# A change to a kernel

A Trainium2 kernel in Tile. Each change is traced through the code before it is run; then its result is given, and at the end why.

## The inputs

The reference program's inputs, by name, type and shape:

~~~text
x: float32 [8, 256, 512]
ctx_2048: float32 [8, 256, 512]
L0_xattn_Wq: float32 [512, 512]
L0_xattn_Wk: float32 [128, 512]
L0_xattn_Wv: float32 [128, 512]
L0_xattn_Wfc: float32 [512, 512]
L0_xattn_bfc: float32 [512]
L0_ffn_gate_weight: float32 [8, 512]
L0_ffn_gate_w: float32 [8, 352, 512]
L0_ffn_up_w: float32 [8, 352, 512]
L0_ffn_down_w: float32 [8, 512, 352]
L0_ffn_sh_gate_w: float32 [704, 512]
L0_ffn_sh_up_w: float32 [704, 512]
L0_ffn_sh_down_w: float32 [512, 704]
~~~

## The kernel

This version passes the check below.

~~~python
from contextlib import ExitStack
import concourse.bass as bass
import concourse.tile as tile
from concourse import mybir
from concourse.masks import make_identity
from concourse._compat import with_exitstack
F32 = mybir.dt.float32
I32 = mybir.dt.int32
ENG = mybir.EngineType
AF = mybir.ActivationFunctionType
ALU = mybir.AluOpType
AX = mybir.AxisListType
P = 128
B, S, D = 8, 256, 512
NT = B * S
NTT = NT // P
NC = D // P
QC = S // P
H, KVH, HD = 32, 8, 16
GH = H // KVH
NG = KVH // 4
KA = HD + 1
N_EXP, F = 8, 352
FS = 704
SCH = [(5, FS - 5 * P)] + [(k, P) for k in range(5)]
FCH = [(0, 128), (128, 128), (256, 96)]
TB = 512
NTB = NT // TB
TOP_K = 2
S_R = NT + P
N_TILE = TOP_K * NT // P - 1 + N_EXP
N_RUN = N_TILE - 2
N_PLAN = N_TILE - N_EXP
W = 528
W_ID = D + N_EXP
EPS = 1e-5
PSUM = bass.MemoryType.PSUM
LAG = 4
UNITS = 8
DEEP = 4
@with_exitstack
def xattn_ffn(
    ctx: ExitStack,
    tc: tile.TileContext,
    x: bass.AP,
    ctxT: bass.AP,
    wq: bass.AP,
    wkv: bass.AP,
    wfc: bass.AP,
    bfc: bass.AP,
    wgate: bass.AP,
    wsg: bass.AP,
    wsd: bass.AP,
    wgu: bass.AP,
    wd: bass.AP,
    out: bass.AP,
):
    nc = tc.nc
    ctx.enter_context(tc.manual_schedule(engines={ENG.PE, ENG.Activation, ENG.DVE, ENG.SP}))
    keep = ctx.enter_context(tc.tile_pool(name="keep", bufs=1))
    dram = ctx.enter_context(tc.tile_pool(name="dram", bufs=1, space=bass.MemoryType.DRAM))
    ps_m = ctx.enter_context(tc.tile_pool(name="ps_m", bufs=3, space=PSUM))
    right = ctx.enter_context(ExitStack())
    left = ctx.enter_context(ExitStack())
    ident = keep.tile([P, P], F32, name="ident")
    make_identity(nc, ident)
    t_exp = keep.tile([P, N_PLAN], I32, name="t_exp")
    t_row = keep.tile([P, N_PLAN], I32, name="t_row")
    t_one = keep.tile([P, N_PLAN, N_EXP], F32, name="t_one")
    t_all = keep.tile([P, 1], I32, name="t_all")
    t_end = keep.tile([P, N_EXP], I32, name="t_end")
    blank = dram.tile([P, W], F32, name="blank")
    rows = dram.tile([N_EXP * S_R + P, W], F32, name="rows")
    feed = Shared(right, tc, ps_m, wsg, wsd, out)
    tail = attention(
        left, tc, ps_m, feed, x, ctxT, wq, wkv, wfc, bfc, wgate, out, ident,
        rows, t_exp, t_row, t_one, t_all, t_end, blank,
    )
    left.close()
    routed(ctx, tc, ps_m, wgu, wd, ident, rows, t_exp, t_row, t_one, t_all, t_end, blank, out, tail, right)
class Shared:
    TOTAL = (11 + 2 * 3) * 1.72
    def __init__(self, ph, tc, ps_m, wsg, wsd, out):
        self.nc, self.ps_m, self.wsg, self.wsd, self.out = tc.nc, ps_m, wsg, wsd, out
        wp = ph.enter_context(tc.tile_pool(name="wsh", bufs=1, side="right"))
        self.sums = ph.enter_context(tc.tile_pool(name="sums", bufs=2, side="right"))
        act = ph.enter_context(tc.tile_pool(name="act", bufs=1, side="right"))
        self.work = ph.enter_context(tc.tile_pool(name="sg", bufs=2, side="right"))
        self.gu = {
            k: wp.tile([P, NC, 2 * n if n == P else P], F32, name=f"gu_w{k}") for k, n in SCH
        }
        self.down = wp.tile([P, len(SCH), D], F32, name="down")
        self.hT, self.acc = {}, {}
        self.act = act.tile([P, len(SCH), S], F32, name="act")
        self.nc.gpsimd.memset(self.act[SCH[0][1] :, SCH[0][0]], 0.0)
    def load(self):
        nc = self.nc
        for k, n in SCH:
            nc.sync.dma_start(self.gu[k], self.wsg[:, :, 2 * P * k : 2 * P * k + 2 * n])
            yield
        nc.sync.dma_start(self.down, self.wsd)
        yield
    def pieces(self, b):
        nc, ps_m = self.nc, self.ps_m
        hT = self.hT.pop(b)
        act = self.act
        for k, n in SCH:
            ps = ps_m.tile([P, 2, S], F32, tag="m", name=f"gu{b}_{k}")
            for i in range(2 if n == P else 1):
                for c in range(NC):
                    nc.tensor.matmul(
                        ps[:, i],
                        lhsT=self.gu[k][:, c, i * P : (i + 1) * P],
                        rhs=hT[:, c],
                        start=(c == 0),
                        stop=(c == NC - 1),
                    )
                if i == 0 and n == P:
                    yield 1.72, True, 0
            gate, up = ps[:n, 0], ps[:, 1] if n == P else ps[n:, 0]
            sg = self.work.tile([P, S], F32, tag="sg", name=f"sg{b}_{k}")
            nc.scalar.activation(sg[:n], gate, AF.Tanh, scale=0.5)
            nc.vector.scalar_tensor_tensor(sg[:n], sg[:n], 1.0, gate, ALU.add, ALU.mult)
            nc.vector.scalar_tensor_tensor(act[:n, k], sg[:n], 0.5, up, ALU.mult, ALU.mult)
            yield 1.72, False, 0
        acc = self.acc.pop(b)
        for q in range(QC):
            ps = ps_m.tile([P, D], F32, tag="m", name=f"o{b}_{q}")
            for i, (k, n) in enumerate(SCH):
                nc.tensor.matmul(
                    ps,
                    lhsT=act[:, k, q * P : (q + 1) * P],
                    rhs=self.down[:, k],
                    start=(i == 0),
                    stop=(i == len(SCH) - 1),
                )
                if i in (1, 3):
                    yield 1.72, True, 0
            nc.vector.tensor_add(acc[q], ps, acc[q])
            t0 = (b * QC + q) * P
            nc.sync.dma_start(self.out[t0 : t0 + P, :], acc[q])
            yield 1.72, False, 0
class Stage:
    def __init__(self, pieces, total, start, due, *after, urgent=False):
        self.pieces, self.total, self.start, self.due = pieces, total, start, due
        self.after, self.urgent = after, urgent
        self.cost, self.over, self.open, self.rest, self.free = 0.0, False, False, 0.0, False
    def step(self):
        piece = next(self.pieces, None)
        if piece is None:
            self.over, self.open, self.free = True, False, False
            return 0.0
        cost, self.open, self.rest, *free = piece
        self.free = bool(free)
        self.cost += cost
        return cost
    def may(self):
        return all(s.over for s in self.after)
    def ready(self):
        return self.rest <= 0 and self.may()
    def ahead(self, now):
        return self.cost / self.total - (now - self.start) / (self.due - self.start)
class Gate:
    over = False
class Others:
    def __init__(self):
        self.stages, self.open, self.cuts = [], [], 0
    def add(self, *stage, **kind):
        s = Stage(*stage, **kind)
        self.stages.append(s)
        return s
    def passed(self, cost, but=None):
        for s in self.stages:
            if s is not but:
                s.rest -= cost
    def step(self, s):
        if self.open and s is not self.open[-1]:
            if s.urgent and not self.open[-1].urgent and self.cuts < 2:
                self.cuts += 1
            else:
                s = self.open[-1]
        cost = s.step()
        self.passed(cost, s)
        if s in self.open:
            self.open.remove(s)
        if s.open:
            self.open.append(s)
        if not self.open:
            self.cuts = 0
        if s.over:
            self.stages.remove(s)
        return cost
    def free(self):
        for s in self.stages[:]:
            while s.free and s.ready():
                s.step()
                if s.over:
                    self.stages.remove(s)
    def fill(self, now, least, most, warm=None):
        done = 0.0
        while done < most:
            self.free()
            some = [s for s in self.stages if s.ready()]
            if some:
                s = min(some, key=lambda s: s.ahead(now))
                if done >= least and s.ahead(now) > 0:
                    break
                done += self.step(s)
            elif warm and done < least:
                warm()
                self.passed(0.44)
                done += 0.44
            else:
                break
        self.free()
    def finish(self, s):
        while not s.over:
            self.free()
            if s.over:
                break
            some = [t for t in self.stages if t.ready()]
            if s.ready():
                self.step(s)
            elif some:
                self.step(min(some, key=lambda t: t.ahead(t.due)))
            else:
                some = [t for t in self.stages if t.may()]
                t = min(some, key=lambda t: t.rest)
                self.passed(t.rest)
                self.step(t)
class Copies:
    def __init__(self, nc):
        self.by = {"ACT": nc.scalar.copy, "DVE": nc.vector.tensor_copy}
        self.free = "ACT"
    def __call__(self, dst, src):
        self.by[self.free](dst, src)
def alone(tc, dma):
    tc.declare_no_dep(dma, group="rows", reason="no two of them write the same row")
    tc.add_to_no_dep_group("rows", dma)
def routed(ctx, tc, ps_m, wgu, wd, ident, rows, t_exp, t_row, t_one, t_all, t_end, blank, out, tail, right):
    nc = tc.nc
    weights = ctx.enter_context(tc.tile_pool(name="weights", bufs=1, reuse_waits="tile"))
    early = ctx.enter_context(tc.tile_pool(name="early", bufs=2, reuse_waits="tile"))
    ps_g = ctx.enter_context(tc.tile_pool(name="ps_g", bufs=2, space=PSUM, reuse_waits="tile"))
    ps_y = ctx.enter_context(tc.tile_pool(name="ps_y", bufs=1, space=PSUM, reuse_waits="tile"))
    wgu_all = weights.tile([P, N_EXP, NC, 2 * F], F32, name="wgu_all")
    wd_all = weights.tile([P, N_EXP, len(FCH), D], F32, name="wd_all")
    because = "worked out on the chip, at most N_EXP - 1 and N_EXP * S_R"
    def value(table, i, engine, top):
        return nc.values_load(
            table[0:1, i : i + 1],
            engines=(engine,),
            min_val=0,
            max_val=top,
            skip_runtime_bounds_check_because=because,
        )
    def up_weights(e):
        nc.sync.dma_start(wgu_all[:, e], wgu[e])
    def down_weights(e):
        nc.sync.dma_start(wd_all[:, e], wd[e])
    xs, xTs, acts, aTs, exps, w1s, ids = {}, {}, {}, {}, {}, {}, {}
    def load(i):
        first = i * S_R if i < N_EXP else value(t_row, i - N_EXP, ENG.SP, N_EXP * S_R)
        xs[i] = early.tile([P, W], F32, tag="xs", bufs=3, name=f"xs{i}")
        nc.sync.dma_start(xs[i], rows[bass.ds(first, P), :])
    def turn(i):
        row = xs.pop(i)
        ps = ps_m.tile([P, NC, P], F32, tag="m", name=f"rx{i}")
        for c in range(NC):
            nc.tensor.transpose(ps[:, c], row[:, c * P : (c + 1) * P], ident)
        xTs[i] = early.tile([P, NC, P], F32, tag="xT", name=f"rxT{i}")
        nc.scalar.copy(xTs[i], ps)
        w1s[i] = early.tile([P, 1], F32, tag="w1", bufs=5, name=f"rw1_{i}")
        if i < N_EXP:
            nc.vector.tensor_copy(w1s[i], row[:, D + i : D + i + 1])
        else:
            wt = early.tile([P, N_EXP], F32, tag="wt", name=f"rw{i}")
            nc.vector.tensor_mul(wt, row[:, D : D + N_EXP], t_one[:, i - N_EXP])
            nc.vector.tensor_reduce(w1s[i], wt, AX.X, ALU.add)
        ids[i] = early.tile([P, 1], I32, tag="id", bufs=6, name=f"rid{i}")
        nc.vector.tensor_copy(ids[i], row[:, W_ID : W_ID + 1].bitcast(I32))
    def up(i):
        e = exps[i] = i if i < N_EXP else value(t_exp, i - N_EXP, ENG.PE, N_EXP - 1)
        gu = [ps_g.tile([P, F], F32, tag=f"g{k}", name=f"rg{i}_{k}") for k in range(2)]
        xT = xTs.pop(i)
        for k in range(2):
            for c in range(NC):
                w = wgu_all[:, bass.ds(e, 1), c, k * F : (k + 1) * F]
                nc.tensor.matmul(
                    gu[k],
                    lhsT=xT[:, c],
                    rhs=w.rearrange("p o f -> p (o f)"),
                    start=(c == 0),
                    stop=(c == NC - 1),
                )
        sg = work.tile([P, F], F32, tag="sg", name=f"rsg{i}")
        nc.scalar.activation(sg, gu[0], AF.Silu)
        acts[i] = work.tile([P, F], F32, tag="act", name=f"ract{i}")
        nc.vector.tensor_mul(acts[i], gu[1], sg)
    def turn_act(i):
        a = acts.pop(i)
        ps = ps_m.tile([P, len(FCH), P], F32, tag="m", name=f"ra{i}")
        for fc, (f0, fn) in enumerate(FCH):
            nc.tensor.transpose(ps[:fn, fc], a[:, f0 : f0 + fn], ident)
        aT = aTs[i] = work.tile([P, len(FCH), P], F32, tag="aT", name=f"raT{i}")
        nc.vector.tensor_copy(aT[:, :2], ps[:, :2])
        nc.vector.tensor_copy(aT[: FCH[2][1], 2], ps[: FCH[2][1], 2])
    def down(i):
        e = exps.pop(i)
        o = ps_y.tile([P, D], F32, tag="y", name=f"ro{i}")
        aT = aTs.pop(i)
        for fc, (_, fn) in enumerate(FCH):
            w = wd_all[:fn, bass.ds(e, 1), fc]
            nc.tensor.matmul(
                o,
                lhsT=aT[:fn, fc],
                rhs=w.rearrange("p o d -> p (o d)"),
                start=(fc == 0),
                stop=(fc == len(FCH) - 1),
            )
        y = work.tile([P, D], F32, tag="y", bufs=3, name=f"ry{i}")
        nc.vector.tensor_scalar(y, o, w1s.pop(i), None, ALU.mult)
        nc.gpsimd.indirect_dma_start(
            out=out,
            out_offset=bass.IndirectOffsetOnAxis(ap=ids.pop(i), axis=0),
            in_=y,
            in_offset=None,
            compute_op=ALU.add,
        )
    up_weights(0)
    down_weights(0)
    for i in range(3):
        load(i)
    for e in (1, 2):
        up_weights(e)
        down_weights(e)
    for e in range(N_EXP):
        to = value(t_end, e, ENG.SP, N_EXP * S_R)
        alone(tc, nc.sync.dma_start(rows[bass.ds(to, P), :], blank).ins)
    while tail.cost < 0.8 * tail.total:
        tail.step()
    turn(0)
    while not tail.over:
        tail.step()
    right.close()
    work = ctx.enter_context(
        tc.tile_pool(name="rwork", bufs=2, side="right", reuse_waits="tile")
    )
    def run(tiles):
        a, n = tiles[0], tiles[-1] + 1
        for i in range(a, n + 1):
            if a + 3 <= i + 2 < n:
                load(i + 2)
            if i + 3 < N_EXP:
                up_weights(i + 3)
                down_weights(i + 3)
            if i + 1 < n:
                turn(i + 1)
            if i < n:
                up(i)
            if a < i:
                down(i - 1)
            if i < n:
                turn_act(i)
    run(range(N_RUN))
    filled = nc.values_load(
        t_all[0:1, 0:1],
        min_val=0,
        max_val=N_PLAN,
        skip_runtime_bounds_check_because=because,
    )
    with tc.If(filled > N_RUN - N_EXP):
        for i in range(N_RUN, min(N_RUN + 3, N_TILE)):
            load(i)
        turn(N_RUN)
        run(range(N_RUN, N_TILE))
def attention(
    ph, tc, ps_m, feed, x, ctxT, wq, wkv, wfc, bfc, wgate, out, ident,
    rows, t_exp, t_row, t_one, t_all, t_end, blank,
):
    nc = tc.nc
    cp = ph.enter_context(tc.tile_pool(name="aconst", bufs=1))
    p1 = ph.enter_context(tc.tile_pool(name="p1", bufs=1))
    p2 = ph.enter_context(tc.tile_pool(name="p2", bufs=2))
    p3 = ph.enter_context(tc.tile_pool(name="p3", bufs=DEEP))
    small = ph.enter_context(tc.tile_pool(name="small", bufs=2))
    late = ph.enter_context(tc.tile_pool(name="late", bufs=1))
    ps_s = ph.enter_context(tc.tile_pool(name="ps_s", bufs=1, space=PSUM))
    ps_av = ph.enter_context(tc.tile_pool(name="ps_av", bufs=1, space=PSUM))
    nc.scalar.preload_act_table_set("exp_and_others")
    before = late.tile([P, P], F32, name="before")
    ones = late.tile([P, P], F32, name="ones")
    nc.gpsimd.memset(ones, 1.0)
    nc.gpsimd.affine_select(
        out=before,
        in_=ones,
        compare_op=ALU.is_gt,
        fill=0.0,
        base=0,
        pattern=[[1, P]],
        channel_multiplier=-1,
    )
    numbers = late.tile([P, N_EXP + NTT], I32, name="numbers")
    nc.gpsimd.iota(numbers[:, :N_EXP], pattern=[[S_R, N_EXP]], base=0, channel_multiplier=0)
    nc.gpsimd.iota(numbers[:, N_EXP:], pattern=[[P, NTT]], base=0, channel_multiplier=1)
    first = late.tile([P, N_EXP], F32, name="first")
    nc.vector.tensor_copy(first, numbers[:, :N_EXP])
    count = late.tile([P, N_EXP], F32, name="count")
    nc.gpsimd.memset(count, 0.0)
    empty = late.tile([P, W], F32, name="empty")
    nc.gpsimd.memset(empty, 0.0)
    nc.gpsimd.iota(
        empty[:, W_ID : W_ID + 1].bitcast(I32), pattern=[[0, 1]], base=NT, channel_multiplier=1
    )
    mhalf = late.tile([P, QC], F32, name="mhalf")
    nc.gpsimd.memset(mhalf, -0.5)
    lower = late.tile([P, N_EXP, N_EXP], F32, name="lower")
    nc.gpsimd.memset(lower, 1.0)
    nc.gpsimd.affine_select(
        out=lower,
        in_=lower,
        compare_op=ALU.is_gt,
        fill=0.0,
        base=0,
        pattern=[[1, N_EXP], [-1, N_EXP]],
        channel_multiplier=0,
    )
    nms = {}
    vs = [cp.tile([P, QC, KVH, 32], F32, name=f"v{i}") for i in range(DEEP)]
    for i, t in enumerate(vs):
        (nc.gpsimd if i else nc.vector).memset(t, 1.0)
    kTs = [cp.tile([P, NG, S], F32, name=f"kT{i}") for i in range(DEEP)]
    for i, t in enumerate(kTs):
        (nc.gpsimd if i else nc.vector).memset(t, 1.0)
    def load_tiles(pool, b, key, bufs):
        tiles = []
        for q in range(QC):
            t = pool.tile([P, D], F32, tag=f"{key}{q}", bufs=bufs, name=f"{key}{b}_{q}")
            nc.sync.dma_start(t, x[(b * QC + q) * P : (b * QC + q + 1) * P, :])
            tiles.append(t)
        return tiles
    def load_batch(b):
        xt = load_tiles(p2, b, "x", 2)
        cT = p2.tile([P, NC, S], F32, tag="cT", name=f"cT{b}")
        nc.sync.dma_start(cT, ctxT[b])
        return xt, cT
    loaded = {0: load_batch(0)}
    wkv_sb = cp.tile([P, NC, 2 * KVH * HD], F32, name="wkv_sb")
    nc.scalar.dma_start(wkv_sb, wkv)
    wq_sb = cp.tile([P, NC, D], F32, name="wq_sb")
    nc.sync.dma_start(wq_sb, wq)
    loaded[1] = load_batch(1)
    bfc_sb = cp.tile([P, D], F32, name="bfc_sb")
    wg_sb = cp.tile([P, NC, 32], F32, name="wg_sb")
    nc.gpsimd.memset(wg_sb, 0.0)
    chunks = cp.tile([P, N_EXP], F32, name="chunks")
    nc.gpsimd.memset(chunks, 0.0)
    for c in range(NC):
        nc.gpsimd.affine_select(
            out=chunks,
            in_=chunks,
            compare_op=ALU.not_equal,
            fill=1.0,
            base=-32 * c,
            pattern=[[-1, N_EXP]],
            channel_multiplier=1,
        )
    wfc_sb = cp.tile([P, NC, D], F32, name="wfc_sb")
    def moments(mv, tile_, q, key):
        st = small.tile([P, 6], F32, tag="st", name=f"st{key}_{q}")
        nc.vector.bn_stats(st, tile_)
        nc.vector.bn_aggr(mv[:, q], st)
    def deviation(mv, b, key):
        rstd = small.tile([P, QC], F32, tag=f"rstd{key}", name=f"rstd{key}{b}")
        nc.vector.tensor_scalar(rstd, mv[:, :, 1], EPS, None, ALU.add)
        nc.gpsimd.tensor_tensor(rstd, rstd, mhalf, ALU.pow)
        return rstd
    def centred(dst, src, mv, rstd, q):
        nc.vector.tensor_scalar(
            dst, src, mv[:, q, 0:1], rstd[:, q : q + 1], ALU.subtract, ALU.mult
        )
    def transposed(row, dst, name):
        ps = ps_m.tile([P, NC, P], F32, tag="m", name=name)
        for c in range(NC):
            nc.tensor.transpose(ps[:, c], row[:, c * P : (c + 1) * P], ident)
        copy(dst, ps)
    copy = Copies(nc)
    qTs, os_, to_route = {}, {}, {}
    def project(b):
        xt, cT = loaded.pop(b)
        mv = small.tile([P, QC, 2], F32, tag="mva", name=f"mva{b}")
        for q in range(QC):
            moments(mv, xt[q], q, f"a{b}")
        rstd = deviation(mv, b, "a")
        yield 0, False, 2.0, True
        for q in range(QC):
            centred(xt[q], xt[q], mv, rstd, q)
        yield 0, False, 0
        v, kT = vs[b % DEEP], kTs[b % DEEP]
        ps = ps_m.tile([P, 2 * S], F32, tag="m", name=f"pkv{b}")
        for c in range(NC):
            nc.tensor.matmul(
                ps[:, :S],
                lhsT=wkv_sb[:, c, : KVH * HD],
                rhs=cT[:, c],
                start=(c == 0),
                stop=(c == NC - 1),
            )
        yield 1.72, True, 0
        for kc in range(QC):
            for c in range(NC):
                nc.tensor.matmul(
                    ps[:, S + kc * P : S + (kc + 1) * P],
                    lhsT=cT[:, c, kc * P : (kc + 1) * P],
                    rhs=wkv_sb[:, c, KVH * HD :],
                    start=(c == 0),
                    stop=(c == NC - 1),
                )
        k = p1.tile([P, S], F32, tag="k", name=f"k{b}")
        copy(k, ps[:, :S])
        copy(
            v[:, :, :, :HD], ps[:, S:].rearrange("p (q g d) -> p q g d", q=QC, d=HD)
        )
        for g in range(KVH):
            G, r = divmod(g, 4)
            dma = nc.scalar if b == 0 and G else nc.sync
            dma.dma_start(kT[32 * r : 32 * r + HD, G], k[g * HD : (g + 1) * HD])
        yield 1.72, False, 0
        xT = p1.tile([P, NC, S], F32, tag="xT", name=f"xT{b}")
        for q in range(QC):
            transposed(xt[q], xT[:, :, q * P : (q + 1) * P], f"tx{b}_{q}")
            yield 0.44, False, 0.8
        if b + 2 < B:
            loaded[b + 2] = load_batch(b + 2)
        qT = qTs[b] = p3.tile([P, NG, GH, S], F32, tag="qT", name=f"qT{b}")
        q = p1.tile([P, NG, 2, S], F32, tag="q", name=f"q{b}")
        for G in range(NG):
            ps = ps_m.tile([P, 2, S], F32, tag="m", name=f"pq{b}_{G}")
            for i in range(2):
                part = slice((2 * G + i) * P, (2 * G + i + 1) * P)
                for c in range(NC):
                    nc.tensor.matmul(
                        ps[:, i],
                        lhsT=wq_sb[:, c, part],
                        rhs=xT[:, c],
                        start=(c == 0),
                        stop=(c == NC - 1),
                    )
                if i == 0:
                    yield 1.72, True, 0
            copy(q[:, G], ps)
            done = slice(G, G + 1) if b == 0 else slice(0, NG if G == NG - 1 else 0)
            for i in range(2):
                for r in range(4):
                    if done.stop:
                        (nc.scalar if b == 0 and i else nc.sync).dma_start(
                            qT[32 * r : 32 * r + HD, done, i::2],
                            q[(4 * i + r) * HD : (4 * i + r + 1) * HD, done],
                        )
            yield 1.72, False, 0
    def unit(k):
        b, k = divmod(k, UNITS)
        G, k = divmod(k, UNITS // NG)
        return b, G, k // QC * 2, k % QC
    def maxima(k):
        b, G, j0, qc = unit(k)
        qT, kT = qTs[b], kTs[b % DEEP]
        ps = ps_s.tile([P, 4, 2, S], F32, tag="s", name=f"s1_{b}_{G}_{qc}_{j0}")
        for j in range(2):
            for r in range(4):
                band = slice(32 * r, 32 * r + HD)
                nc.tensor.matmul(
                    ps[:, r, j],
                    lhsT=qT[band, G, j0 + j, qc * P : (qc + 1) * P],
                    rhs=kT[band, G],
                    start=True,
                    stop=True,
                )
        if qc == 0:
            nms[b, G, j0] = small.tile([P, QC, 4, 2], F32, tag="nm", bufs=3, name=f"nm{b}_{G}_{j0}")
        nc.vector.tensor_reduce(nms[b, G, j0][:, qc], ps, AX.X, ALU.max, negate=True)
    def place(k):
        b, G, j0, _ = unit(k)
        nm = nms.pop((b, G, j0))
        ps = ps_m.tile([P, S], F32, tag="m", name=f"tn{b}_{G}_{j0}")
        for qc in range(QC):
            nc.tensor.transpose(
                ps[: 2 * 4, qc * P : (qc + 1) * P], nm[:, qc].rearrange("p r j -> p (r j)"), ident
            )
        row = small.tile([2 * 4, S], F32, tag="nmT", bufs=1, name=f"nmT{b}_{G}_{j0}")
        nc.scalar.copy(row, ps[: 2 * 4])
        under = qTs[b].rearrange("(r x) g j s -> r x g j s", x=32)[:, HD, G, j0 : j0 + 2]
        nc.scalar.dma_start(under, row)
    def weights(k):
        b, G, j0, kc = unit(k)
        if k % UNITS == 0:
            os_[b] = p2.tile([P, NC, S], F32, tag="o", name=f"o{b}")
        qT, kT = qTs[b], kTs[b % DEEP]
        ps = ps_s.tile([P, 4, 2, S], F32, tag="s", name=f"s2_{b}_{G}_{kc}_{j0}")
        for r in range(4):
            band = slice(32 * r, 32 * r + KA)
            nc.tensor.matmul(
                ps[:, r],
                lhsT=kT[band, G, kc * P : (kc + 1) * P],
                rhs=qT[band, G, j0 : j0 + 2],
                start=True,
                stop=True,
            )
        ex = p2.tile([P, 4, 2, S], F32, tag="ex", name=f"ex{b}_{G}_{kc}_{j0}")
        nc.scalar.activation(ex, ps, AF.Exp, scale=HD**-0.5)
        return ex
    avs = {}
    def values(k, ex):
        b, G, j0, kc = unit(k)
        if kc == 0:
            avs[k] = ps_av.tile([P, 2, S], F32, tag="av", name=f"av{b}_{G}_{j0}")
        av = avs[k - kc]
        for r in range(4):
            nc.tensor.matmul(
                av[32 * r : 32 * r + 32],
                lhsT=vs[b % DEEP][:, kc, 4 * G + r],
                rhs=ex[:, r],
                start=(kc == 0),
                stop=(kc == QC - 1),
            )
        if kc == QC - 1:
            divide(b, G, j0, avs.pop(k - kc))
    def divide(b, G, j0, av):
        turned = p2.tile([P, 2, S // 32, 32], F32, tag="avt", name=f"avt{b}_{G}_{j0}")
        nc.vector.transpose(
            turned.rearrange("p j a m -> p (j a m)"), av.rearrange("p j s -> p (j s)")
        )
        rec = small.tile([P, 2, S // 32, 1], F32, tag="rec", name=f"rec{b}_{G}_{j0}")
        nc.vector.reciprocal(rec, turned[:, :, :, HD : HD + 1])
        both = p2.tile([P, S // 32, 2, HD], F32, tag="both", name=f"both{b}_{G}_{j0}")
        nc.vector.tensor_mul(
            both.rearrange("p a j d -> p j a d"),
            turned[:, :, :, :HD],
            rec.to_broadcast([P, 2, S // 32, HD]),
        )
        nc.vector.transpose(
            os_[b][:, G * 2 + j0 // 2], both.rearrange("p a j d -> p (a j d)")
        )
    def close(b):
        acc = feed.acc[b] = load_tiles(feed.sums, b, "acc", 2)
        for q in range(QC):
            nc.gpsimd.tensor_add(acc[q], acc[q], bfc_sb)
        o = os_.pop(b)
        yield 0, False, 2.4
        mv = small.tile([P, QC, 2], F32, tag="mvf", name=f"mvf{b}")
        for qc in range(QC):
            ps = ps_m.tile([P, D], F32, tag="m", name=f"fc{b}_{qc}")
            for c in range(NC):
                nc.tensor.matmul(
                    ps,
                    lhsT=o[:, c, qc * P : (qc + 1) * P],
                    rhs=wfc_sb[:, c],
                    start=(c == 0),
                    stop=(c == NC - 1),
                )
                if c == 1:
                    yield 1.72, True, 0
            nc.vector.tensor_add(acc[qc], ps, acc[qc])
            moments(mv, acc[qc], qc, f"f{b}")
            if qc == 0:
                yield 1.72, False, 0
        rstd = deviation(mv, b, "f")
        yield 1.72, False, 2.6, True
        n_rows = []
        for qc in range(QC):
            n = small.tile([P, W], F32, tag="row", bufs=4, name=f"lnf{b}_{qc}")
            centred(n[:, :D], acc[qc], mv, rstd, qc)
            n_rows.append(n)
        yield 0, False, 1.6
        hT = feed.hT[b] = feed.sums.tile([P, NC, S], F32, tag="hT", name=f"hT{b}")
        for qc, n in enumerate(n_rows):
            transposed(n, hT[:, :, qc * P : (qc + 1) * P], f"th{b}_{qc}")
            yield 0.44, False, 1.0
        to_route[b] = hT, n_rows
    def ranks(s, n, name):
        shape = [P, QC, n, n]
        mine, other = s.unsqueeze(3).to_broadcast(shape), s.unsqueeze(2).to_broadcast(shape)
        gt = small.tile(shape, F32, tag=f"gt{n}", bufs=1, name=f"gt{name}")
        nc.vector.tensor_tensor(gt, other, mine, ALU.is_gt)
        eq = small.tile(shape, F32, tag=f"eq{n}", bufs=1, name=f"eq{name}")
        nc.vector.tensor_tensor(eq, other, mine, ALU.is_equal)
        nc.vector.tensor_mul(eq, eq, lower[:, :n, :n].unsqueeze(1).to_broadcast(shape))
        nc.vector.tensor_add(gt, gt, eq)
        rank = small.tile([P, QC, n], F32, tag=f"rank{n}", bufs=2, name=f"rank{name}")
        nc.vector.tensor_reduce(rank, gt, AX.X, ALU.add)
        return rank
    def router(b, rest):
        hT, n_rows = to_route.pop(b)
        ps = ps_m.tile([P, S], F32, tag="m", name=f"lc{b}")
        for c in range(NC):
            nc.tensor.matmul(
                ps[32 * c : 32 * c + 32], lhsT=wg_sb[:, c], rhs=hT[:, c], start=True, stop=True
            )
        parts = small.tile([P, S], F32, tag="parts", bufs=1, name=f"parts{b}")
        copy(parts, ps)
        yield 0.6, False, 1.2
        ps = ps_m.tile([P, QC, N_EXP], F32, tag="m", name=f"lg{b}")
        for qc in range(QC):
            nc.tensor.matmul(
                ps[:, qc],
                lhsT=parts[:, qc * P : (qc + 1) * P],
                rhs=chunks,
                start=True,
                stop=True,
            )
        shape = [P, QC, N_EXP]
        top = small.tile([P, QC, 1], F32, tag="top", name=f"top{b}")
        nc.vector.tensor_reduce(top, ps, AX.X, ALU.max)
        s = small.tile(shape, F32, tag="score", name=f"score{b}")
        nc.vector.tensor_tensor(s, ps, top.to_broadcast(shape), ALU.subtract)
        nc.scalar.activation(s, s, AF.Exp)
        yield 0.45, False, 1.5 + rest, True
        total = small.tile([P, QC, 1], F32, tag="total", name=f"total{b}")
        nc.vector.tensor_reduce(total, s, AX.X, ALU.add)
        nc.vector.reciprocal(total, total)
        nc.vector.tensor_mul(s, s, total.to_broadcast(shape))
        pairs = s.rearrange("p q (g e) -> p q g e", e=2)
        best = small.tile([P, QC, 4], F32, tag="best", name=f"best{b}")
        nc.vector.tensor_reduce(best, pairs, AX.X, ALU.max)
        yield 0, False, rest, True
        gr = ranks(best, 4, f"g{b}")
        yield 0, False, rest, True
        gm = small.tile([P, QC, 4], F32, tag="gm", name=f"gm{b}")
        nc.vector.tensor_scalar(gm, gr, 2.0, None, ALU.is_lt)
        nc.vector.tensor_mul(pairs, pairs, gm.unsqueeze(3).to_broadcast([P, QC, 4, 2]))
        yield 0, False, rest, True
        er = ranks(s, N_EXP, f"e{b}")
        sel = small.tile(shape, F32, tag="sel", name=f"sel{b}")
        nc.vector.tensor_scalar(sel, er, float(TOP_K), None, ALU.is_lt)
        nc.vector.tensor_mul(s, s, sel)
        yield 0, False, 3.0
        pos = ps_m.tile([P, 2, QC, N_EXP], F32, tag="m", name=f"pos{b}")
        flat = sel.rearrange("p q e -> p (q e)")
        for k, m in enumerate((before, ones)):
            nc.tensor.matmul(
                pos[:, k].rearrange("p q e -> p (q e)"), lhsT=m, rhs=flat, start=True, stop=True
            )
        place = small.tile(shape, F32, tag="place", name=f"place{b}")
        for qc in range(QC):
            nc.vector.tensor_add(place[:, qc], count, first)
            nc.vector.tensor_add(place[:, qc], place[:, qc], pos[:, 0, qc])
            nc.vector.tensor_add(count, count, pos[:, 1, qc])
        yield 0.9, False, rest, True
        for qc in range(QC):
            tt = b * QC + qc
            nc.vector.tensor_copy(n_rows[qc][:, D : D + N_EXP], s[:, qc])
            nc.gpsimd.tensor_copy(
                n_rows[qc][:, W_ID : W_ID + 1].bitcast(I32),
                numbers[:, N_EXP + tt : N_EXP + tt + 1],
            )
            nc.gpsimd.memset(n_rows[qc][:, W_ID + 1 :], 0.0)
        for k in range(TOP_K):
            mine = small.tile(shape, F32, tag="mine", name=f"mine{b}_{k}")
            nc.vector.scalar_tensor_tensor(mine, er, float(k), place, ALU.is_equal, ALU.mult)
            at = small.tile([P, QC, 1], F32, tag="at", name=f"at{b}_{k}")
            nc.vector.tensor_reduce(at, mine, AX.X, ALU.add)
            idx = small.tile([P, QC, 1], I32, tag="idx", bufs=4, name=f"idx{b}_{k}")
            nc.vector.tensor_copy(idx, at)
            for qc in range(QC):
                send(n_rows[qc], idx[:, qc])
            yield 0, False, rest, True
    def send(row, idx):
        dma = nc.gpsimd.indirect_dma_start(
            out=rows,
            out_offset=bass.IndirectOffsetOnAxis(ap=idx, axis=0),
            in_=row,
            in_offset=None,
        ).ins
        alone(tc, dma)
    def plan():
        behind = late.tile([P, N_EXP], F32, name="behind")
        nc.vector.tensor_add(behind, count, first)
        nc.vector.tensor_copy(t_end, behind)
        n16 = late.tile([P, NTT], F32, name="n16")
        nc.vector.tensor_copy(n16, numbers[:, N_EXP:])
        nc.vector.tensor_scalar(n16, n16, n16[:, 0:1], float(P), ALU.subtract, ALU.add)
        yield 0, False, 0, True
        shape = [P, N_EXP, NTT]
        more = late.tile(shape, F32, name="more")
        nc.vector.tensor_tensor(
            more,
            count.unsqueeze(2).to_broadcast(shape),
            n16.unsqueeze(1).to_broadcast(shape),
            ALU.is_gt,
        )
        tiles = late.tile([P, N_EXP], F32, name="tiles")
        nc.vector.tensor_reduce(tiles, more, AX.X, ALU.add)
        shape = [P, N_EXP, N_EXP]
        upto = late.tile(shape, F32, name="upto")
        nc.vector.tensor_mul(upto, lower, tiles.unsqueeze(1).to_broadcast(shape))
        start = late.tile([P, N_EXP], F32, name="start")
        nc.vector.tensor_reduce(start, upto, AX.X, ALU.add)
        end = late.tile([P, N_EXP], F32, name="end")
        nc.vector.tensor_add(end, start, tiles)
        yield 0, False, 0, True
        nt_i = late.tile([P, N_PLAN], I32, name="nt_i")
        nc.gpsimd.iota(nt_i, pattern=[[1, N_PLAN]], base=0, channel_multiplier=0)
        n_t = late.tile([P, N_PLAN], F32, name="n_t")
        nc.vector.tensor_copy(n_t, nt_i)
        shape = [P, N_PLAN, N_EXP]
        mine = n_t.unsqueeze(2).to_broadcast(shape)
        here = small.tile([P, W], F32, tag="row", bufs=4, name="here")
        here = here[:, : N_PLAN * N_EXP].rearrange("p (t e) -> p t e", e=N_EXP)
        nc.vector.tensor_tensor(here, mine, end.unsqueeze(1).to_broadcast(shape), ALU.is_ge)
        e_t = late.tile([P, N_PLAN], F32, name="e_t")
        nc.vector.tensor_reduce(e_t, here, AX.X, ALU.add)
        nc.vector.tensor_tensor(t_one, mine, start.unsqueeze(1).to_broadcast(shape), ALU.is_ge)
        nc.vector.tensor_sub(t_one, t_one, here)
        yield 0, False, 0, True
        base = late.tile([P, N_EXP], F32, name="base")
        nc.vector.scalar_tensor_tensor(base, start, float(-P), first, ALU.mult, ALU.add)
        nc.vector.tensor_mul(here, t_one, base.unsqueeze(1).to_broadcast(shape))
        row = late.tile([P, N_PLAN], F32, name="row")
        nc.vector.tensor_reduce(row, here, AX.X, ALU.add)
        nc.vector.scalar_tensor_tensor(row, n_t, float(P), row, ALU.mult, ALU.add)
        nc.vector.tensor_scalar(row, row, float(P), None, ALU.add)
        no = late.tile([P, N_PLAN], F32, name="no")
        nc.vector.tensor_scalar(no, e_t, N_EXP - 0.5, None, ALU.is_gt)
        rest = late.tile([P, N_PLAN], F32, name="rest")
        nc.vector.tensor_scalar(rest, row, -1.0, float(N_EXP * S_R), ALU.mult, ALU.add)
        nc.vector.tensor_mul(rest, rest, no)
        nc.vector.tensor_add(row, row, rest)
        nc.vector.tensor_copy(t_row, row)
        nc.vector.tensor_sub(e_t, e_t, no)
        nc.vector.tensor_copy(t_exp, e_t)
        nc.vector.tensor_copy(t_all, end[:, N_EXP - 1 :])
        yield 0, False, 0.0
    PROJECT = 6 * 1.72 + 2 * 0.44
    CLOSE = 2 * (0.44 + 2 * 1.72)
    ROUTER = 0.6 + 0.45 + 0.9
    def warm():
        ps = ps_m.tile([P, NC, P], F32, tag="m", name="warm")
        for c in range(2):
            nc.tensor.matmul(ps[:, c], lhsT=ident, rhs=ident, start=True, stop=True)
    n = B * UNITS
    order = [("max", k) for k in range(LAG)]
    for k in range(UNITS):
        order += [("max", k + LAG)] if k + LAG < UNITS else []
        order.append(("exp", k))
    order += [("max", k + UNITS) for k in range(LAG)]
    for k in range(UNITS, n):
        order += [("max", k + LAG)] if k + LAG < n else []
        order.append(("exp", k))
    others = Others()
    for _ in range(8):
        warm()
    projected = [others.add(project(0), PROJECT, 0, 1)]
    others.finish(projected[0])
    gates = {}
    for b in range(1, B):
        start = -LAG if b < DEEP else UNITS * b - 5.5 * LAG
        projected.append(
            others.add(project(b), PROJECT, start, UNITS * b - 1.5 * LAG, projected[-1])
        )
        if b >= DEEP:
            gates[b] = Gate()
            projected[b].after += (gates[b],)
    shared, routers, ex, now = [], [], {}, -LAG
    to_place, to_sum = [], []
    def beside():
        for k in to_sum if len(to_sum) == QC else ():
            values(k, ex.pop(k))
            others.passed(1.0)
            b, k = divmod(k, UNITS)
            if k == UNITS - 1:
                closed(b)
            if k % QC == QC - 1:
                to_sum.clear()
        for k in to_place:
            place(k)
            others.passed(0.22)
        to_place.clear()
    def closed(b):
        end = UNITS * (b + 1)
        if b + DEEP in gates:
            gates[b + DEEP].over = True
        cl = others.add(close(b), CLOSE, end, end + 4.5, *shared[-2:-1], urgent=b == B - 1)
        routers.append(
            others.add(
                router(b, 1.0 if b < B - 2 else 0.0),
                ROUTER,
                end + 4,
                end + 11,
                cl,
                *routers[-1:],
                urgent=b == B - 1,
            )
        )
        shared.append(
            others.add(feed.pieces(b), feed.TOTAL, end + 6, end + 16.5, cl, *shared[-1:])
        )
    def transfers():
        nc.sync.dma_start(wfc_sb, wfc)
        yield
        nc.sync.dma_start(bfc_sb, bfc.partition_broadcast(P))
        nc.sync.dma_start(wg_sb[:, :, :N_EXP], wgate)
        yield
        yield from feed.load()
        nc.sync.dma_start(out[NT:, :], empty[:, :D])
        nc.sync.dma_start(rows[N_EXP * S_R :, :], empty)
        nc.sync.dma_start(blank, empty)
        yield
        nc.sync.dma_start(
            rows[: N_EXP * S_R].rearrange("(e s) w -> s e w", s=S_R)[:P],
            empty.unsqueeze(1).to_broadcast([P, N_EXP, W]),
        )
    loads = transfers()
    others.fill(-LAG, 2.0, 2.0, warm)
    for i, (what, k) in enumerate(order):
        dull = warm if i < 44 else None
        if what == "max":
            if k % UNITS == 0:
                others.finish(projected[k // UNITS])
            copy.free = "ACT"
            maxima(k)
            others.passed(1.0)
            gap = 2.9
            work = 1.0 * (len(to_sum) == QC) * QC
            beside()
            if k % QC == QC - 1:
                to_place.append(k)
            most = 4.6
        else:
            copy.free = "DVE"
            now = k
            ex[k] = weights(k)
            others.passed(1.1)
            gap = 2.2
            work = 1.0 * (len(to_sum) == QC) * QC + 0.44 * len(to_place)
            beside()
            to_sum.append(k)
            most = 4.3 if k + LAG < n else 6.0
        others.fill(now, gap - work, most - work, dull)
        if i >= 2:
            next(loads, None)
    copy.free = "ACT"
    beside()
    others.finish(routers[-1].after[0])
    others.finish(routers[-1])
    others.finish(others.add(plan(), 1.0, 0, 1))
    for s in shared[:-1]:
        others.finish(s)
    return shared[-1]
def kernel(**inputs):
    import numpy as np
    import concourse.bacc as bacc
    from concourse.bass_utils import run_bass_kernel_spmd
    a = {k: np.asarray(v) for k, v in inputs.items()}
    def chunked(w):
        return w.T.reshape(NC, P, -1).transpose(1, 0, 2)
    def up(w):
        return w.reshape(-1, F, D).transpose(0, 2, 1).reshape(-1, NC, P, F).transpose(0, 2, 1, 3)
    def down(w):
        t = np.zeros((w.shape[0], len(FCH) * P, D), w.dtype)
        t[:, :F] = w
        return t.reshape(-1, len(FCH), P, D).transpose(0, 2, 1, 3)
    def shared_up(gate, up):
        parts = []
        for k, n in sorted(SCH):
            parts += [chunked(w[k * P : k * P + n]) for w in (gate, up)]
        return np.concatenate(parts, axis=2)
    def shared_down(w):
        t = np.zeros((len(SCH) * P, D), w.dtype)
        t[:FS] = w.T
        return t.reshape(len(SCH), P, D).transpose(1, 0, 2)
    arrays = {
        "x": a["x"].reshape(NT, D),
        "ctxT": a["ctx_2048"].transpose(0, 2, 1).reshape(B, NC, P, S).transpose(0, 2, 1, 3),
        "wq": chunked(a["L0_xattn_Wq"])
        .reshape(P, NC, NG, 4, 2, 2, HD)
        .transpose(0, 1, 2, 4, 5, 3, 6)
        .reshape(P, NC, D),
        "wkv": np.concatenate([chunked(a["L0_xattn_Wk"]), chunked(a["L0_xattn_Wv"])], axis=2),
        "wfc": np.ascontiguousarray(a["L0_xattn_Wfc"].T)
        .reshape(NG, 4, 2, 2, HD, D)
        .transpose(1, 3, 4, 0, 2, 5)
        .reshape(P, NC, D),
        "bfc": a["L0_xattn_bfc"],
        "wgate": chunked(a["L0_ffn_gate_weight"]),
        "wsg": shared_up(a["L0_ffn_sh_gate_w"], a["L0_ffn_sh_up_w"]),
        "wsd": shared_down(a["L0_ffn_sh_down_w"]),
        "wgu": np.concatenate([up(a["L0_ffn_gate_w"]), up(a["L0_ffn_up_w"])], axis=3),
        "wd": down(a["L0_ffn_down_w"].transpose(0, 2, 1)),
    }
    arrays = {k: np.ascontiguousarray(v) for k, v in arrays.items()}
    nc = bacc.Bacc("TRN2", target_bir_lowering=False, num_devices=1)
    args = [nc.dram_tensor(k, v.shape, F32, kind="ExternalInput").ap() for k, v in arrays.items()]
    args.append(nc.dram_tensor("y", (NT + P, D), F32, kind="ExternalOutput").ap())
    with tile.TileContext(nc) as tc:
        xattn_ffn(tc, *args)
    r = run_bass_kernel_spmd(nc, [arrays], core_ids=[0])
    return r.results[0]["y"][:NT].reshape(B, S, D)
~~~

## The check

Each version is built for the chip and then run in the instruction-level simulator with its race detector on. The run must end, and the outputs must be finite and agree with the reference within bounds. A version can fail by a data race, a semaphore race, a deadlock, NaN or inf, wrong values, a read of memory that it has not written, or a refusal by the build. The simulator fills memory that was never written with NaN and refuses most reads of bytes that still belong to an earlier tile. Tile gives a tile its slot at its first write; tiles of one tag take their slots in the order in which the code first writes them, while other ready work may be reordered; a deadlock over slots is found when the kernel is built.

## Change 1, to the kernel above

~~~diff
--- before.py
+++ after.py
@@ -37,7 +37,7 @@
 PSUM = bass.MemoryType.PSUM
 LAG = 4
 UNITS = 8
-DEEP = 4
+DEEP = 5
 @with_exitstack
 def xattn_ffn(
     ctx: ExitStack,
@@ -407,7 +407,7 @@
     nc.vector.tensor_copy(first, numbers[:, :N_EXP])
     count = late.tile([P, N_EXP], F32, name="count")
     nc.gpsimd.memset(count, 0.0)
-    empty = late.tile([P, W], F32, name="empty")
+    empty = small.tile([P, W], F32, tag="row", bufs=4, name="empty")
     nc.gpsimd.memset(empty, 0.0)
     nc.gpsimd.iota(
         empty[:, W_ID : W_ID + 1].bitcast(I32), pattern=[[0, 1]], base=NT, channel_multiplier=1
@@ -435,12 +435,15 @@
     def load_tiles(pool, b, key, bufs):
         tiles = []
         for q in range(QC):
-            t = pool.tile([P, D], F32, tag=f"{key}{q}", bufs=bufs, name=f"{key}{b}_{q}")
+            if pool:
+                t = pool.tile([P, D], F32, tag=f"{key}{q}", bufs=bufs, name=f"{key}{b}_{q}")
+            else:
+                t = feed.down[:, q]
             nc.sync.dma_start(t, x[(b * QC + q) * P : (b * QC + q + 1) * P, :])
             tiles.append(t)
         return tiles
     def load_batch(b):
-        xt = load_tiles(p2, b, "x", 2)
+        xt = load_tiles(None if b == 1 else p2, b, "x", 1)
         cT = p2.tile([P, NC, S], F32, tag="cT", name=f"cT{b}")
         nc.sync.dma_start(cT, ctxT[b])
         return xt, cT
@@ -521,17 +524,23 @@
         copy(
             v[:, :, :, :HD], ps[:, S:].rearrange("p (q g d) -> p q g d", q=QC, d=HD)
         )
-        for g in range(KVH):
-            G, r = divmod(g, 4)
-            dma = nc.scalar if b == 0 and G else nc.sync
-            dma.dma_start(kT[32 * r : 32 * r + HD, G], k[g * HD : (g + 1) * HD])
+        def put(G, dma):
+            for r in range(4):
+                g = 4 * G + r
+                dma.dma_start(kT[32 * r : 32 * r + HD, G], k[g * HD : (g + 1) * HD])
+        put(0, nc.sync)
+        if b > 0:
+            put(1, nc.sync)
         yield 1.72, False, 0
         xT = p1.tile([P, NC, S], F32, tag="xT", name=f"xT{b}")
         for q in range(QC):
             transposed(xt[q], xT[:, :, q * P : (q + 1) * P], f"tx{b}_{q}")
             yield 0.44, False, 0.8
-        if b + 2 < B:
-            loaded[b + 2] = load_batch(b + 2)
+        if b == 0:
+            put(1, nc.scalar)
+        nxt = b + 1 if b > 0 else 2
+        if nxt < B and nxt not in loaded and b != 1:
+            loaded[nxt] = load_batch(nxt)
         qT = qTs[b] = p3.tile([P, NG, GH, S], F32, tag="qT", name=f"qT{b}")
         q = p1.tile([P, NG, 2, S], F32, tag="q", name=f"q{b}")
         for G in range(NG):
@@ -626,13 +635,13 @@
         if kc == QC - 1:
             divide(b, G, j0, avs.pop(k - kc))
     def divide(b, G, j0, av):
-        turned = p2.tile([P, 2, S // 32, 32], F32, tag="avt", name=f"avt{b}_{G}_{j0}")
+        turned = p2.tile([P, 2, S // 32, 32], F32, tag="avt", bufs=1, name=f"avt{b}_{G}_{j0}")
         nc.vector.transpose(
             turned.rearrange("p j a m -> p (j a m)"), av.rearrange("p j s -> p (j s)")
         )
         rec = small.tile([P, 2, S // 32, 1], F32, tag="rec", name=f"rec{b}_{G}_{j0}")
         nc.vector.reciprocal(rec, turned[:, :, :, HD : HD + 1])
-        both = p2.tile([P, S // 32, 2, HD], F32, tag="both", name=f"both{b}_{G}_{j0}")
+        both = p2.tile([P, S // 32, 2, HD], F32, tag="both", bufs=1, name=f"both{b}_{G}_{j0}")
         nc.vector.tensor_mul(
             both.rearrange("p a j d -> p j a d"),
             turned[:, :, :, :HD],
@@ -745,7 +754,7 @@
             nc.vector.tensor_add(place[:, qc], count, first)
             nc.vector.tensor_add(place[:, qc], place[:, qc], pos[:, 0, qc])
             nc.vector.tensor_add(count, count, pos[:, 1, qc])
-        yield 0.9, False, rest, True
+        yield 0.45, False, rest, True
         for qc in range(QC):
             tt = b * QC + qc
             nc.vector.tensor_copy(n_rows[qc][:, D : D + N_EXP], s[:, qc])
@@ -832,7 +841,7 @@
         yield 0, False, 0.0
     PROJECT = 6 * 1.72 + 2 * 0.44
     CLOSE = 2 * (0.44 + 2 * 1.72)
-    ROUTER = 0.6 + 0.45 + 0.9
+    ROUTER = 0.6 + 0.45 + 0.45
     def warm():
         ps = ps_m.tile([P, NC, P], F32, tag="m", name="warm")
         for c in range(2):
@@ -919,7 +928,7 @@
             copy.free = "ACT"
             maxima(k)
             others.passed(1.0)
-            gap = 2.9
+            gap = 3.2 if len(to_sum) == QC else 2.6
             work = 1.0 * (len(to_sum) == QC) * QC
             beside()
             if k % QC == QC - 1:
@@ -930,7 +939,7 @@
             now = k
             ex[k] = weights(k)
             others.passed(1.1)
-            gap = 2.2
+            gap = 2.1
             work = 1.0 * (len(to_sum) == QC) * QC + 0.44 * len(to_place)
             beside()
             to_sum.append(k)
~~~

### Trace

**1. The hunks.**
- `DEEP = 5`: `vs`, `kTs` and the `qT` tag go from 4 to 5 slots. The gate distance and project starts change too.
- `empty` moves from `late` to `small`, tag "row", bufs 4, shared with `lnf*` and `here`.
- `load_tiles`/`load_batch`: tags x0/x1 get one slot each. Batch 1 lands in `feed.down[:, 0]` and `[:, 1]`.
- `put` splits the kT DMAs, and G=1 of batch 0 moves behind the transposes, on ACT. The next x load is issued one batch ahead.
- avt and both get one slot.
- Router cost 0.9 becomes 0.45, with `ROUTER` to match; the gaps become 3.2/2.6 and 2.1.

**2. Space, in bytes per partition, each tile padded to 32.**
- keep: 512+128+128+992+32+32 = 1824.
- Right side: gu 2048+5·4096 = 22528, down 12288, acc 8192, hT 8192, act 6144, sg 2048; sum 59392.
- aconst: v 10240, kT 10240, wkv 4096, wq 8192, bfc 2048, wg 512, chunks 32, wfc 8192; sum 43552.
- p1: 1024+4096+4096 = 9216.
- p2: x 4096, cT 8192, o 8192, ex 16384, avt 2048, both 1024; sum 39936.
- p3: 5·8192 = 40960.
- small: row 4·2112 = 8448, nmT 1024, parts 1024, gt8/eq8 1024, the rest about 2048; sum about 13568.
- late without `empty`: about 3232.

The total is about 211680. The Trainium skill's SBUF page gives 224 KiB active less 16 KiB of descriptor scratch, about 208 KiB. About 1.2 KiB remains, so the printed tiles fit. The change itself adds 12288 and frees 2112+4096+2048+1024 = 9280. PSUM pools are untouched.

**3. Is batch 1's x overwritten by the shared weights before it is read?** `feed.load()` writes all of `self.down`. `transfers()` advances once per order item from i=2: wfc at 2, bfc and wg at 3, six gu loads at 4 to 9, down at i=10. The reads of x1 must therefore be traced before i=10, or they would take weights.

Running the stages: `others.finish(projected[0])` ends project 0. In `others.fill(-LAG, 2.0, 2.0, warm)` only project 1 may run. Its first step does the moments and yields rest 2.0. Five warms pass 2.2, and the closing `free()` runs the centring.

At i=0, least is 2.6: two pieces of 1.72 run, done is 3.44, the stage is ahead and the fill breaks. At i=1 the first transpose runs (0.44, rest 0.8), two warms pass 0.88, and the second transpose runs at done 1.32. Both transposes are traced at i=1. The down load nine items later is an ordinary write after read on a tracked tile, and SP waits for PE. Those PE instructions need nothing from a later SP DMA. The load rewrites all six chunks, so no x1 remains for `pieces`.

**4. Operands of the borrowed tile.** `feed.down[:, q]` is [128, 512] fp32 in SBUF. `bn_stats`, `tensor_scalar` in place and `transpose` take the same shape as before. `if pool` sees None only for b == 1, and `close` passes `feed.sums`.

**5. One x slot: is a load ever requested while its predecessor still has reads ahead?** Project 0 traces both transposes, then `nxt` = 2 loads x2 into x0's slot. Its cT2 takes cT0's slot, whose matmuls are already traced. Project 1 loads nothing because of `b != 1`. Project 2 loads 3 after its own transposes, and cT3 takes the slot of cT1, read in project 1. Project 6 loads 7, and project 7 gives `nxt` = 8, which fails `nxt < B`. Each `loaded.pop(b)` finds its key, and each load stands after the last read of the slot.

**6. `put`.** For b = 0, `put(0, nc.sync)` writes four bands, and `put(1, nc.scalar)` the other four after the transposes. For b > 0 both go on SP at once. The closure's `k` is never rebound in `project`; `q` is, but `put` does not use it. The p1 slot of `k` is next written by project 1, wholly after project 0. All eight bands are traced before `maxima(0)`.

**7. `empty` in tag "row".** It is first written first, so the sequence is empty, lnf0_0, lnf0_1, lnf1_0, lnf1_1. The fifth needs the slot of `empty`. The last reads of `empty` are traced at i=11 and i=12 (`out`, `rows`, `blank`, then the broadcast). `exp 7` stands at i=15, and batch 1 closes eight units later, so lnf1_1 is requested after those reads and waits for them. These DMAs have no later dependency on SP.

From there each lnf b_q still follows lnf (b-2)_q by four. `here` is index 17 and takes lnf6_0's slot, whose sends are traced because `routers[-1]` is finished first. The rows are initialised at i=12, before any `send`, since router 0 is added only after unit 7.

**8. Five deep.** Project 5 reuses `vs[0]`, `kTs[0]` and qT slot 0. `gates[5]` opens in `closed(0)`, after the last `values` of batch 0; all `maxima`, `place` and `weights` of that batch precede it. `max 40` finishes project 5 long after. The memsets cover all five buffers, so the ones row at HD and the ones column exist for index 4 as well.

**9. One slot for avt and both.** The writes and reads are all DVE in `divide`, in program order: `turned` is written, read by the reciprocal and the multiply, then `both` is read by the last transpose. The Trainium skill's VectorE page warns that DRAIN alone does not make a same-engine read after write safe; here Tile adds the semaphores. The next call's write comes after every read.

**10. Could the new pacing delay a release past a new claim?** o, acc, hT and row are two batches deep. Close b is guarded by `shared[-2:-1]` for acc and hT. o of b+2 is claimed at its first write, the last transpose of its first `divide`, about two units after unit 8(b+2) and so about ten units after close b may start, and close is due at 4.5. Work per unit is about (11.2+7.76+1.5+29.24)/8 = 6.2. The caps allow about 3.6+4.1 = 7.7 when a stage is behind. Router b is due at end+11, while rows of b+2 are claimed after end+16. The max gap averages 2.9 as before, and exp loses 0.1. Margin remains, though only estimated here, not traced through every unit.

**11. Weighing.** No certain fault appears. The riskiest access is x1 in `feed.down`, closed by both transposes being traced at i=1 against the down load at i=10. Residual risks are the roughly 1.2 KiB of space and a slot deadlock from the altered pacing. The forecast is that the version passes.

Verdict before the run: it passes the check (chance of passing: 83 in 100).

### Result

The version passed the check.

## Why change 1 passed

A near version deadlocked:

~~~text
DeadlockException: Deadlock detected!
Tile x6_0_962 (needed by I-963, InstDMACopy from kernel.py::442) is waiting for a slot of tag 'x0' of pool 'p2' (bufs=1); all of that tag's slots are held by x5_0_771.
Tile s2_1_0_0_0_1097 (needed by I-1098, InstMatmult from kernel.py::610) is waiting for a slot of tag 's' of pool 'ps_s' (bufs=1); all of that tag's slots are held by s1_1_1_0_0_1054.
If the tiles on a line above must be live at the same time, raise bufs= for their tag or give some of them another tag.
  line 1002, in kernel: with tile.TileContext(nc) as tc:
~~~

From that version to this one:

~~~diff
--- before.py
+++ after.py
@@ -539,6 +539,7 @@
         if b == 0:
             put(1, nc.scalar)
-        if b + 2 < B:
-            loaded[b + 2] = load_batch(b + 2)
+        nxt = b + 1 if b > 0 else 2
+        if nxt < B and nxt not in loaded and b != 1:
+            loaded[nxt] = load_batch(nxt)
         qT = qTs[b] = p3.tile([P, NG, GH, S], F32, tag="qT", name=f"qT{b}")
         q = p1.tile([P, NG, 2, S], F32, tag="q", name=f"q{b}")
@@ -939,5 +940,5 @@
             ex[k] = weights(k)
             others.passed(1.1)
-            gap = 2.2
+            gap = 2.1
             work = 1.0 * (len(to_sum) == QC) * QC + 0.44 * len(to_place)
             beside()
~~~

Tags `x0`/`x1` have one slot each, so load b is safe in the SP order when it stands after every read of the previous holder. `nxt = b + 1 if b > 0 else 2` with `b != 1` ensures this: project 0 loads x2 after its own transposes, project 1 loads nothing, and projects 2 to 6 each load the next batch after `transposed(xt[q], ...)`.

The near version kept `loaded[b + 2] = load_batch(b + 2)`. There project 4 asks for x6 while x5, loaded by project 3, is unread. Its readers are in project 5, which is gated until `closed(0)`. The message says this directly: x6_0 waits for 'x0' (bufs=1), held by x5_0. `manual_schedule` names SP, so later SP transfers stand behind x6.

The second line shows PE unable to start s2_1_0_0_0 because s1_1_1_0_0 still holds its slot; PE therefore never reaches x5's transposes. The middle link is not named. Likely the DVE reduction that frees s1 is stuck behind work needing an SP transfer queued after x6, such as close 0's `acc` loads. The near version also had gap 2.2 against 2.1; no run separates the two edits, but the held tag points to the load order. The rule comes from code and message.

On a chip. No chip run of this version is shown, and a pass in the simulator leaves that open.

The trace in hindsight. Step 5 decided it: it asked whether an x load is requested while its predecessor still has reads ahead, and ran batches 0, 1, 2, 6 and 7. That is exactly where the near version broke. One false phrase, in step 1: "The next x load is issued one batch ahead". Batch 0 issues x2, two ahead, and batch 1 issues none; step 5 has it right. The byte sums recount to 211680, leaving about 1,200, and the i=1 and i=10 items hold. Step 10 is an estimate, as it says. The pass settles its doubt over pacing and the doubt over space. Step 11 ranks x1 in `feed.down` as riskiest, while the near run failed on the slot of `x0`.

To carry over. When a tag is cut to one slot under a fixed queue order, check for each load that all reads of the tile it replaces stand earlier in the code, including reads in a stage held back by a gate.
